# A change to a kernel

A Trainium2 kernel in Tile for eight cores. Each change is traced through the code before it is run; then its result is given, and at the end why.

## The inputs

From the reference program:

~~~python
kernel_name = 'mk_sandwich_d1_jaxref_r8_aa481d'
_drawn_inputs = setup_float32
def setup_float32(seed: int=0):
    np.random.seed(seed)
    _w = jnp.asarray
    def _L0_attn_setup():
        import jax, jax.numpy as jnp
        import numpy as np
        B, N, C = (2, 256, 128)
        H = 16
        D = C // H
        key = jax.random.key(0)
        ks = jax.random.split(key, 5)
        s = 0.02
        return {'x': jax.random.normal(ks[0], (B, N, C), dtype=jnp.float32), 'qkv_w': jax.random.normal(ks[1], (C, 3 * C), dtype=jnp.float32) * s, 'qkv_b': jax.random.normal(ks[2], (3 * C,), dtype=jnp.float32) * s, 'proj_w': jax.random.normal(ks[3], (C, C), dtype=jnp.float32) * s, 'proj_b': jax.random.normal(ks[4], (C,), dtype=jnp.float32) * s}
    _L0_attn_in = _L0_attn_setup()
    def _L0_ffn_setup():
        import jax, jax.numpy as jnp
        import numpy as np
        D_IN, D_HID = (128, 512)
        def _ternary(key, shape):
            return jax.random.randint(key, shape, -1, 2).astype(jnp.float32)
        def _tlin(x, w, s):
            return jnp.einsum('bsi,oi->bso', x, w) * s
        key = jax.random.key(0)
        ks = jax.random.split(key, 12)
        inv = lambda fan: 1.0 / np.sqrt(fan).astype(np.float32)
        return {'x': jax.random.normal(ks[0], (4, 256, D_IN), dtype=jnp.float32), 'w1_w': _ternary(ks[1], (D_HID, D_IN)), 'w1_s': jax.random.uniform(ks[2], (D_HID,), dtype=jnp.float32) * inv(D_IN), 'w2_w': _ternary(ks[3], (D_HID, D_IN)), 'w2_s': jax.random.uniform(ks[4], (D_HID,), dtype=jnp.float32) * inv(D_IN), 'h1_w': _ternary(ks[5], (D_HID, D_HID)), 'h1_s': jax.random.uniform(ks[6], (D_HID,), dtype=jnp.float32) * inv(D_HID), 'h2_w': _ternary(ks[7], (D_HID, D_HID)), 'h2_s': jax.random.uniform(ks[8], (D_HID,), dtype=jnp.float32) * inv(D_HID), 'w3_w': _ternary(ks[9], (D_IN, D_HID)), 'w3_s': jax.random.uniform(ks[10], (D_IN,), dtype=jnp.float32) * inv(D_HID)}
    _L0_ffn_in = _L0_ffn_setup()
    _d = {'L0_attn_x': _L0_attn_in['x'], 'L0_attn_qkv_w': _L0_attn_in['qkv_w'], 'L0_attn_qkv_b': _L0_attn_in['qkv_b'], 'L0_attn_proj_w': _L0_attn_in['proj_w'], 'L0_attn_proj_b': _L0_attn_in['proj_b'], 'L0_ffn_w1_w': _L0_ffn_in['w1_w'], 'L0_ffn_w1_s': _L0_ffn_in['w1_s'], 'L0_ffn_w2_w': _L0_ffn_in['w2_w'], 'L0_ffn_w2_s': _L0_ffn_in['w2_s'], 'L0_ffn_h1_w': _L0_ffn_in['h1_w'], 'L0_ffn_h1_s': _L0_ffn_in['h1_s'], 'L0_ffn_h2_w': _L0_ffn_in['h2_w'], 'L0_ffn_h2_s': _L0_ffn_in['h2_s'], 'L0_ffn_w3_w': _L0_ffn_in['w3_w'], 'L0_ffn_w3_s': _L0_ffn_in['w3_s']}
    _x0 = _d['L0_attn_x']
    _d['L0_attn_x'] = jax.random.normal(jax.random.fold_in(jax.random.key(0), 1), (16, 512, 128), dtype=_x0.dtype)
    del _x0
    return _d
def setup_float32(seed=0):
    import zlib
    import numpy as np
    out = dict(_drawn_inputs(seed))
    spreads = {}
    factors = {}
    for name, (base, spread) in spreads.items():
        noise = np.random.default_rng([zlib.crc32(name.encode()), seed]).standard_normal(out[name].shape)
        drawn = base * np.exp(spread * noise) if base else spread * noise
        out[name] = jnp.asarray(drawn.astype(out[name].dtype))
    for name, factor in factors.items():
        out[name] = (out[name] * factor).astype(out[name].dtype)
    return out
def setup_inputs():
    return {k: jnp.asarray(v).astype(jnp.bfloat16) for k, v in setup_float32(0).items()}
~~~

## The kernel

This version passes the check below. Parts that the changes do not touch are left out, as marked.

~~~python
import numpy as np
import concourse.bass as bass
import concourse.tile as tile
from concourse import mybir
from concourse.libnrt import PhysicalAddress
from concourse.replica_groups import get_cc_xor_peer_info
from concourse.libnrt import get_dma_mask_from_physical, logical_to_physical_core_id
from concourse.masks import make_identity
F32 = mybir.dt.float32
BF = mybir.dt.bfloat16
I32 = mybir.dt.int32
AF = mybir.ActivationFunctionType
OP = mybir.AluOpType
ET = mybir.EngineType
AX = mybir.AxisListType
P = 128
C = 128
H = 16
D = 8
EPS = 1e-5
SCALE = float(D) ** -0.5
# ... lines 22 to 28 stand in the diff
        self.deps = [d for d in deps if d is not None]
        self.frees = list(frees)
# ... lines 31 to 37 stand in the diff
    def add(self, *a, **k):
        op = Op(*a, **k)
        op.id = len(self.ops)
        self.ops.append(op)
        return op
# ... lines 43 to 49 stand in the diff
        banks = [()] * n
        wait = [len(o.deps) for o in self.ops]
        users = [[] for _ in range(n)]
        for o in self.ops:
            for d in o.deps:
                users[d.id].append(o)
        pending = {}
        def admit(o):
            e = o.eng[0]
# ... lines 59 to 65 stand in the diff
                admit(o)
        order = []
        while pending:
            tail = self.last is not None and end[self.last.id] is not None
            cand = {}
            got = {}
            for r, o in pending.values():
                start = r
                for e in o.eng:
                    if free[e] > start:
                        start = free[e]
                if o.need:
                    if o.need not in got:
                        got[o.need] = self.pick(o.need, avail, tail)
                    bk = got[o.need]
# ... lines 81 to 88 stand in the diff
                first = min(c)[0]
                x = min((y for y in c if y[0] <= first + 120), key=lambda y: (y[1], y[0], y[2]))
                limit = x[0] + (x[3].dur + x[3].cols * 0.7) * 0.6
                soon = [y for y in c if y[1] < x[1] - 5 and y[0] < limit]
                if soon:
# ... lines 94 to 98 left out
            start, _, k, o = pick
            del pending[k]
            if o.need:
                banks[k] = got[o.need]
                for b in banks[k]:
                    avail[b] = None
            dur = o.dur
            e = o.eng[0]
            if o.table and o.table != table:
                table = o.table
# ... lines 109 to 122 stand in the diff
                if not wait[u.id]:
                    admit(u)
        if len(order) < n:
            return None
        return end, order, banks
    def run(self, t0, prio=None):
        end, order, banks = self.plan(t0, prio or [o.prio for o in self.ops])
        for o in order:
            o.banks = banks[o.id]
        for o in order:
            o.fn(*([o.banks] if o.need else []))
    @staticmethod
    def pick(need, avail, tail):
        if need == "pair2":
            ks = sorted((k for k in range(3) if avail[2 * k] is not None and avail[2 * k + 1] is not None),
                        key=lambda k: max(avail[2 * k], avail[2 * k + 1]))
# ... lines 139 to 141 left out
        kind, n = need
        pool = (6, 7) if kind == "m" and not tail else range(8)
        bs = sorted((b for b in pool if avail[b] is not None), key=lambda b: avail[b])
        if kind == "m" and tail and len(bs) < 4:
# ... lines 146 to 149 left out
def kernel(tc, ins, outs):
    nc = tc.nc
    x_in = ins["L0_attn_x"]
    out = outs[0]
    import contextlib
    es = contextlib.ExitStack()
    with es:
# ... lines 157 to 163 stand in the diff
        solo = [psum.tile([P, 512], F32, name=f"solo{k}", offset=2048 * k) for k in range(8)]
        def bank(b, shape=None, dt=F32):
            v = early[b - 8][:] if b >= 8 else solo[b][:]
            if dt == BF:
                v = v.bitcast(BF)
# ... lines 169 to 174 left out
            return v[:, 0:size].rearrange(f"p ({' '.join(names)}) -> p {' '.join(names)}", **dict(zip(names[1:], shape[1:])))
        es.enter_context(tc.manual_schedule(engines={ET.Activation, ET.PE, ET.DVE, ET.Pool}))
        x_sb = [cst.tile([P, 2, 2, C], BF, name=f"x{b}") for b in range(2)]
        wqkv = cst.tile([P, 384], BF, name="wqkv")
        brow0 = cst.tile([1, 384], BF, name="brow0")
        bvB = cst.tile([P, 128], BF, name="bvB")
        pbB = cst.tile([P, 128], BF, name="pbB")
        projw = cst.tile([P, 128], BF, name="projw")
# ... lines 183 to 185 left out
        nc.sync.dma_start(out=brow0[:], in_=qkvb[:].unsqueeze(0))
        nc.sync.dma_start(out=x_sb[1][:], in_=x_in[1, :, :].rearrange("(u p t) c -> p u t c", u=2, t=2))
        nc.sync.dma_start(out=bvB[:], in_=qkvb[256:384].unsqueeze(0).broadcast_to([P, 128]))
        nc.sync.dma_start(out=pbB[:], in_=ins["L0_attn_proj_b"][:].unsqueeze(0).broadcast_to([P, 128]))
        wnat = {}
        snat = {}
        for nm, o, i in (("w1", 512, 128), ("w2", 512, 128), ("h1", 512, 512), ("h2", 512, 512), ("w3", 128, 512)):
            oc = o // P
            wnat[nm] = cst.tile([P, oc, i], BF, name=f"wn_{nm}")
            snat[nm] = cst.tile([P, oc], BF, name=f"sn_{nm}")
            nc.sync.dma_start(out=wnat[nm][:], in_=ins[f"L0_ffn_{nm}_w"][:, :].rearrange("(p oc) i -> p oc i", oc=oc))
            nc.sync.dma_start(out=snat[nm][:], in_=ins[f"L0_ffn_{nm}_s"][:].rearrange("(p oc) -> p oc", oc=oc))
            if nm == "w2":
                nc.sync.dma_start(out=projw[:], in_=ins["L0_attn_proj_w"][:, :])
        ident = cst.tile([P, P], BF, name="ident")
# ... lines 201 to 206 stand in the diff
        nc.vector.memset(one_row[:], 1.0)
        epsc = cst.tile([P, 1], F32, name="epsc")
        nc.vector.memset(epsc[:], EPS)
        warm = cst.tile([1, 1], F32, name="warm")
        nc.scalar.activation(warm[:], one1[:], AF.Sqrt)
        onec = cst.tile([P, 1], BF, name="onec")
        nc.vector.memset(onec[:], 1.0)
        wqk = cst.tile([P, 2, 4, P], BF, name="wqk")
        nc.vector.memset(wqk[:], 0.0)
        brow = cst.tile([1, 2, 4, P], BF, name="brow")
        nc.vector.memset(brow[:], 0.0)
        nc.vector.memset(brow[:, 1, :, :].rearrange("p j (i e) -> p (j i) e", i=4)[:, :, D:D + 1], 1.0)
        negmax = [cst.tile([P, 4, 512], BF, name=f"negmax{b}") for b in range(2)]
        vaug = [cst.tile([P, 4, H, 32], BF, name=f"vaug{b}") for b in range(2)]
        nc.gpsimd.memset(negmax[0][:].rearrange("p j q -> p (j q)").bitcast(F32), 0.0)
        serial = [0]
        class Norm:
            def __init__(self, n):
                serial[0] += 1
                k = serial[0]
                self.n = n
                self.st = cst.tile([P, n, 6], F32, name=f"st{k}")
                self.mv = cst.tile([P, n, 2], F32, name=f"mv{k}")
                self.ve = cst.tile([P, n, 1], F32, name=f"ve{k}")
                self.r = cst.tile([P, n, 1], F32, name=f"rs{k}")
            def stats(self, srcs):
                for k, v in enumerate(srcs):
                    nc.vector.bn_stats(self.st[:, k, :], v)
                for k in range(self.n):
                    nc.vector.bn_aggr(self.mv[:, k, :], self.st[:, k, :])
            def rstd(self):
                nc.gpsimd.tensor_scalar(self.ve[:], self.mv[:, :, 1:2], EPS, None, op0=OP.add)
                nc.gpsimd.tensor_tensor(self.r[:], self.ve[:], nhalf[:, 0:self.n].unsqueeze(2), op=OP.pow)
# ... lines 240 to 247 left out
        xn = [cst.tile([P, 4, C], BF, name=f"xn{b}") for b in range(2)]
        norm0 = [(Norm(2), Norm(2)), Norm(4)]
        def ln_stats(b):
            norm0[b].stats([x_sb[b][:, u, t, :] for u in range(2) for t in range(2)])
        def ln_apply(b):
            for k in range(4):
                nc.vector.tensor_scalar(xn[b][:, k, :], x_sb[b][:, k // 2, k % 2, :], norm0[b].mean(k), norm0[b].rs(k), op0=OP.subtract, op1=OP.mult)
        def ln0_apply(h, ts=(0, 1)):
            for t in ts:
                nc.vector.tensor_scalar(xn[0][:, 2 * h + t, :], x_sb[0][:, h, t, :], norm0[0][h].mean(t), norm0[0][h].rs(t), op0=OP.subtract, op1=OP.mult)
        for h in range(2):
            norm0[0][h].stats([x_sb[0][:, h, t, :] for t in range(2)])
        wsq = cst.tile([P, 256], BF, name="wsq")
        nc.scalar.activation(wsq[:], wqkv[:, 0:256], AF.Square)
        bsq = cst.tile([1, 256], BF, name="bsq")
# ... lines 263 to 275 left out
        fill_wqk(1)
        norm0[0][1].root()
        nc.scalar.activation(warm[:], one1[:], AF.Exp)
        fill_brow(0)
# ... lines 280 to 285 stand in the diff
        hn = cst.tile([1, 32], F32, name="hn")
        norm0[0][0].invert()
        ln0_apply(0)
        nc.vector.tensor_reduce(hn[:], cps.rearrange("p (g e) -> p g e", e=D), axis=AX.X, op=OP.add)
        norm0[0][1].invert()
        hp = cst.tile([1, 16], F32, name="hp")
        nc.vector.tensor_tensor(hp[:], hn[:, 0:16], hn[:, 16:32], op=OP.mult)
        hm = cst.tile([1, 1], F32, name="hm")
        flag = cst.tile([1, 1], I32, name="flag")
        limit = (SAFE / (129.0 * SCALE)) ** 2
        bcol = cst.tile([P, 10], F32, name="bcol")
        bps = bank(7)[:, 0:10]
        qT = [[cst.tile([P, 512], BF, name=f"qT{b}{j}") for j in range(4)] for b in range(2)]
        kT = [[cst.tile([P, 512], BF, name=f"kT{b}{j}") for j in range(4)] for b in range(2)]
        xnTs = [cst.tile([P, 512], BF, name=f"xnT{b}") for b in range(2)]
        ALL = slice(0, 512)
        def turn_x(b, bk, ks=range(4)):
            tp = bank(bk, dt=BF)
            for k in ks:
                nc.tensor.transpose(tp[:, k * P:(k + 1) * P], xn[b][:, k, :], ident[:])
        def turn_x_evac(b, bk, sl=ALL):
            nc.vector.tensor_copy(xnTs[b][:, sl], bank(bk, dt=BF)[:, sl])
        def qk_mm(b, j, which, bk, sl=ALL):
            nc.tensor.matmul(bank(bk)[:, sl], lhsT=wqk[:, which, j, :], rhs=xnTs[b][:, sl], start=True, stop=True)
        def qk_evac(b, j, which, bk, act=False, slow=False, sl=ALL):
            bias = bcol[:, which * 4 + j:which * 4 + j + 1]
            dst = (qT, kT)[which][b][j]
            if act:
                nc.scalar.activation(dst[:, sl], bank(bk)[:, sl], AF.Identity, bias=bias)
            elif which == 0 and not slow:
                nc.vector.scalar_tensor_tensor(dst[:, sl], bank(bk)[:, sl], bias, negmax[b][:, j, sl], op0=OP.add, op1=OP.add)
            else:
                nc.vector.tensor_scalar(dst[:, sl], bank(bk)[:, sl], bias, None, op0=OP.add)
        dense = [cst.tile([P, 512], BF, name=f"dense{w}") for w in range(2)]
        def dense_mm(w, bk):
            nc.tensor.matmul(bank(bk), lhsT=wqkv[:, w * 128:(w + 1) * 128], rhs=xnTs[1][:], start=True, stop=True)
        def dense_evac(w, bk):
            nc.vector.tensor_scalar(dense[w][:], bank(bk), bcol[:, 8 + w:9 + w], None, op0=OP.add)
# ... lines 324 to 328 left out
        def blank(w):
            for j in range(4):
                nc.gpsimd.memset((qT, kT)[w][1][j][:].bitcast(F32), ones_pair if w else 0.0)
        def v_mm(b, bk):
            for k in range(4):
                nc.tensor.matmul(bank(bk)[:, k * P:(k + 1) * P], lhsT=xnTs[b][:, k * P:(k + 1) * P], rhs=wqkv[:, 256:384], start=True, stop=True)
        def v_evac(b, bk):
            nc.vector.tensor_tensor(
                vaug[b][:, :, :, 0:D], bank(bk, (4, H, D)),
# ... lines 338 to 367 left out
        for nm in wnat:
# ... lines 369 to 371 left out
        def scale_weight(nm, a, lo, hi):
            ws, sf = wS[nm]
            if a == 0 and lo == 0:
                nc.gpsimd.tensor_scalar(sf[:], snat[nm][:], 0.5 if nm == "w2" else 1.0, None, op0=OP.mult)
            nc.gpsimd.tensor_scalar(ws[:, a, lo:hi], wnat[nm][:, a, lo:hi], sf[:, a:a + 1], None, op0=OP.mult)
        def turn_weight(nm, g, bk):
            ws = wS[nm][0]
            oc, i = ws.shape[1], ws.shape[2]
            ic = i // P
            for n, (k, a) in enumerate([(k, a) for k in range(ic) for a in range(oc)][g * 8:g * 8 + 8]):
                src = ws[:, a, :].rearrange("p (m c) -> p c m", c=ic)[:, k, :] if ic > 1 else ws[:, a, :]
                nc.tensor.transpose(bank(bk, (8, P), BF)[:, n, :], src, ident[:])
# ... lines 384 to 387 left out
        NU = len(UNITS)
        nq = [P * len(ts) for _, _, ts in UNITS]
# ... lines 390 to 397 left out
        def scores(g, bks):
            u, j, ks = groups[g]
            b, qh, ts = UNITS[u]
            q0 = qh * 256 + ts[0] * P
            n = nq[u]
            for x, kt in enumerate(ks):
                for i in range(4):
                    nc.tensor.matmul(pair[bks[i] // 2][:, bks[i] % 2, :].rearrange("p (k q) -> p k q", q=n)[:, x, :], lhsT=kT[b][j][32 * i:32 * i + 32, kt * P:(kt + 1) * P],
                                     rhs=qT[b][j][32 * i:32 * i + 32, q0:q0 + n],
                                     start=True, stop=True, tile_position=(32 * i, 0))
        def expo(g, c, bks):
            u, j, ks = groups[g]
            pt = ptp.tile([P, 2, len(ks), nq[u]], BF, name="pt")
            nc.scalar.activation(pt[:].rearrange("p h k q -> p h (k q)"), pair[bks[2 * c] // 2][:], AF.Exp, scale=SCALE)
            pts[g, c] = pt
        def units(nm, shape, dt=BF):
            return [cst.tile([P] + shape(len(UNITS[u][2])), dt, name=f"{nm}{u}") for u in range(NU)]
        o_sb = units("o_sb", lambda n: [n, H, D])
        oT = units("oT", lambda n: [n * P])
        oU = units("oU", lambda n: [4, n * P])
        pa = units("pa", lambda n: [n, C], F32)
        x1 = units("x1", lambda n: [n, C], F32)
        xn2 = units("xn2", lambda n: [n, C])
        xn2T = units("xn2T", lambda n: [n * P])
# ... lines 422 to 427 left out
        gT = units("gT", lambda n: [4, n * P])
        hp1 = units("hp1", lambda n: [4, n * P])
        h1 = units("h1", lambda n: [4, n * P])
# ... lines 431 to 433 left out
        def nt(u):
            return range(len(UNITS[u][2]))
        def av(u, j, gs, bk):
# ... lines 437 to 447 left out
        def av_evac(u, j, bk):
            n = len(nt(u))
            po = bank(bk, (n, 4, D + 1))
            rc = rec[u][:, :, 4 * j:4 * j + 4, :]
            nc.vector.reciprocal(rc, po[:, :, :, D:D + 1])
            nc.vector.tensor_tensor(o_sb[u][:, :, 4 * j:4 * j + 4, :], po[:, :, :, 0:D], rc.broadcast_to([P, n, 4, D]), op=OP.mult)
        def avt(u, j, gs, bk):
            b = UNITS[u][0]
            for g in gs:
                for x, kt in enumerate(groups[g][2]):
                    for i in range(4):
                        nc.tensor.matmul(bank(bk)[32 * i:32 * i + 32, 0:nq[u]], lhsT=vaug[b][:, kt, 4 * j + i, :], rhs=pts[g, i // 2][:, i % 2, x, :],
                                         start=(kt == 0), stop=(kt == 3), skip_group_check=True, tile_position=(0, 32 * i))
        def avt_evac(u, j, bk):
            nc.vector.tensor_copy(oU[u][:, j, :], bank(bk)[:, 0:nq[u]])
        def turn_o(u, bk):
            tp = bank(bk, (len(nt(u)), 4, P), BF)
            for t in nt(u):
                for j in range(4):
                    nc.tensor.transpose(tp[:, t, j, :], oU[u][:, j, t * P:(t + 1) * P], ident[:])
        def turn_o_evac(u, bk):
            n = len(nt(u))
            tp = bank(bk, (n, H, 32), BF)
            nc.vector.reciprocal(rec[u][:], tp[:, :, :, D:D + 1])
            nc.vector.tensor_tensor(o_sb[u][:], tp[:, :, :, 0:D], rec[u][:].broadcast_to([P, n, H, D]), op=OP.mult)
# ... lines 473 to 475 left out
        def proj_bias(u, bk):
            for t in nt(u):
                nc.tensor.matmul(bank(bk)[:, t * P:(t + 1) * P], lhsT=one_row[:], rhs=pbB[0:1, :], start=(t == 0), stop=False, skip_group_check=True)
        def proj(u, bk, direct):
            for t in nt(u):
                nc.tensor.matmul(bank(bk)[:, t * P:(t + 1) * P], lhsT=oT[u][:, t * P:(t + 1) * P], rhs=projw[:], start=not direct, stop=True, skip_group_check=direct)
# ... lines 482 to 488 left out
        def nshift(u, nm):
            nc.gpsimd.tensor_tensor(mr[u][:], nm.mv[:, :, 0:1], nm.r[:], op=OP.mult)
            nc.gpsimd.tensor_scalar(mr[u][:], mr[u][:], -1.0, None, op0=OP.mult)
        def out_shift(u, nm):
            nm.rstd()
            nc.gpsimd.tensor_tensor(nm.ve[:], nm.mv[:, :, 0:1], nm.r[:], op=OP.mult)
            nc.gpsimd.tensor_tensor(nm.ve[:], mr[u][:], nm.ve[:], op=OP.subtract)
        def out_scale(u, nm, bk):
            for t in nt(u):
                nc.scalar.activation(y[u][:, t, :], bank(bk)[:, t * P:(t + 1) * P], AF.Identity, bias=nm.ve[:, t, :], scale=nm.rs(t))
        def out_add(u):
            nc.gpsimd.tensor_tensor(yo[u][:], y[u][:], x1[u][:], op=OP.add)
# ... lines 501 to 503 left out
        def turn2(u, src, bk):
            for t in nt(u):
                nc.tensor.transpose(bank(bk, dt=BF)[:, t * P:(t + 1) * P], src(t), ident[:])
        def turn2_evac(u, dst, bk):
            nc.vector.tensor_copy(dst[:], bank(bk, dt=BF)[:, 0:nq[u]])
# ... lines 509 to 511 left out
        def layer_in(w, u, h, bk):
            for o in range(2):
                nc.tensor.matmul(half(u, bk)[:, o, :], lhsT=wT[w][:, 0, 2 * h + o, :], rhs=xn2T[u][:], start=True, stop=True)
        def layer_h(w, src, u, h, os_, is_, bk):
            for o in os_:
                for i in is_:
                    nc.tensor.matmul(half(u, bk)[:, o, :], lhsT=wT[w][:, i, 2 * h + o, :], rhs=src[u][:, i, :],
                                     start=(i == 0 and o == 0), stop=(i == 3), skip_group_check=True)
        def out_mm(u, bk):
            for t in nt(u):
                for i in range(4):
                    nc.tensor.matmul(bank(bk)[:, t * P:(t + 1) * P], lhsT=h2[u][:, i, t * P:(t + 1) * P], rhs=wT["w3"][:, i, 0, :], start=(i == 0), stop=(i == 3))
        def out_center(u, nm, bk):
            for t in nt(u):
                nc.vector.tensor_scalar(y[u][:, t, :], bank(bk)[:, t * P:(t + 1) * P], nm.mean(t), None, op0=OP.subtract)
        def out_final(u, nm):
            for t in nt(u):
                nc.vector.scalar_tensor_tensor(yo[u][:, t, :], y[u][:, t, :], nm.rs(t), x1[u][:, t, :], op0=OP.mult, op1=OP.add)
        slots = []
        for u in range(NU):
            if UNITS[u][:2] not in slots:
                slots.append(UNITS[u][:2])
        gath = [cst.tile([P, 8, 2, C], BF, name=f"gath{s}") for s in range(len(slots))]
        def part(u, r):
# ... lines 536 to 539 left out
        def open_cc():
            cch.append(es.enter_context(tc.collective(replica_groups=[list(range(8))], shared_outs=[g[:] for g in gath], sems=NU)))
        def send(us_):
            cc = cch[0]
            for arm in tc.SwitchCoreId([ET.Pool, ET.SP], n=128):
# ... lines 545 to 547 left out
                if rank == 0:
# ... lines 549 to 552 left out
                    for s, (b, qh) in enumerate(slots):
# ... lines 554 to 557 left out
                        for u in mine:
                            nc.gpsimd.tensor_copy(part(u, 0), yo[u][:])
# ... lines 560 to 562 left out
                else:
                    mask = get_dma_mask_from_physical(arm.pa.phys, rp.phys)
                    for u in us_:
                        cc.remote_dma(part(u, rank), yo[u][:], remote_sem=cc.sems[u], pid=rp.pnc, routing_id=rp.rid, dma_engine_mask=mask)
        LO, HI = slice(0, 256), slice(256, 512)
        for s in range(2):
            for j in range(4):
# ... lines 570 to 576 stand in the diff
        nc.vector.tensor_scalar(flag[:], hm[:], limit, None, op0=OP.is_gt)
        qk_mm(0, 0, 0, 9, LO)
        qk_mm(0, 0, 1, 8, LO)
        qk_evac(0, 0, 1, 8, act=True, sl=LO)
# ... lines 581 to 586 stand in the diff
        pl = Planner()
        n = len(groups)
        def evac(src, dur, fn, prio, eng="DVE", deps=(), which=None):
            k = 0 if which is None else which
            return pl.add(eng, dur, lambda: fn(src.banks[k]), [src] + list(deps), prio, frees=[(src, which)])
# ... lines 592 to 609 stand in the diff
        for j in (2, 3):
            for w in range(2):
                plan_qk(0, j, w, [tx0], 0.4 + j)
        st1 = pl.add("DVE", 1150, lambda: ln_stats(1), [tx0], 8)
        pw1 = pl.add("POOL", 1300, norm0[1].rstd, [st1], 0)
        ap1 = pl.add("DVE", 900, lambda: ln_apply(1), [pw1], 4.5)
        def aug1():
# ... lines 617 to 633 stand in the diff
        for j in range(4):
            ready[1, j] = [settle]
        scaled = {}
        wready = {}
        def plan_weight(nm, prio, step):
            i = wnat[nm].shape[2]
# ... lines 640 to 651 stand in the diff
        plan_weight("h1", 13, 256)
        plan_weight("h2", 15.2, 256)
        plan_weight("w3", 15.3, 256)
        pl.add("POOL", 1500, open_cc, (), 12.6)
# ... lines 656 to 680 stand in the diff
        def plan_unit(u):
            late = u == z
            kind = "late" if late else "m"
            q = (2 if late else 8) + 0.1 * u
# ... lines 685 to 742 stand in the diff
                    e = pl.add("ACT", 50 + 214 * k, lambda h=h, sl=sl: nc.scalar.activation(dst[u][:, sl, :], half(u, a[h].banks[0]), AF.Gelu), [m, a[h]], pr)
                    e.table = "gelu"
                    e.frees = [(a[h], None)]
                    outs_.append(e)
                return outs_
            if u < z - 2:
                es_ = []
                for h, sl in enumerate(HALF):
# ... lines 751 to 757 stand in the diff
                    e.frees = [(a, None)]
                    es_.append(e)
                ge = pl.add("ACT", 95 + 427 * k, lambda: nc.scalar.activation(h1[u][:], hp1[u][:], AF.Gelu), es_ + [last], 15 + u)
                ge.table = "gelu"
                hs = [ge, ge]
            else:
# ... lines 764 to 781 stand in the diff
~~~

## The check

Each version is built for the chip and then run in the instruction-level simulator with its race detector on. The run must end, and the outputs must be finite and agree with the reference within bounds. A version can fail by a data race, a semaphore race, a deadlock, NaN or inf, wrong values, a read of memory that it has not written, or a refusal by the build. The simulator fills memory that was never written with NaN and refuses most reads of bytes that still belong to an earlier tile. Tile gives a tile its slot at its first write; tiles of one tag take their slots in the order in which the code first writes them, while other ready work may be reordered; a deadlock over slots is found when the kernel is built.

## Change 1, to the kernel above

~~~diff
--- before.py
+++ after.py
@@ -22,7 +22,8 @@
 SAFE = 70.0
 UNITS = ((0, 0, (0, 1)), (0, 1, (0, 1)), (1, 0, (0, 1)), (1, 1, (0,)), (1, 1, (1,)))
 class Op:
-    def __init__(self, eng, dur, fn, deps=(), prio=50, cols=0, need=None, frees=()):
+    def __init__(self, eng, dur, fn, deps=(), prio=50, cols=0, need=None, frees=(), mode=0):
+        self.mode = mode
         self.eng = eng if isinstance(eng, tuple) else (eng,)
         self.dur, self.fn, self.prio, self.need = dur, fn, prio, need
         self.cols, self.weight = cols if isinstance(cols, tuple) else (cols, cols)
@@ -31,7 +32,14 @@
         self.banks = ()
         self.table = None
 class Planner:
-    HOP = {"ACT": 230, "DVE": 130, "PE": 130, "POOL": 200, "SP": 200}
+    HOP = {
+        "ACT": {"PE": 197, "DVE": 155, "POOL": 80, "SP": 200, "ACT": 0},
+        "DVE": {"PE": 197, "ACT": 142, "POOL": 70, "SP": 200, "DVE": 60},
+        "PE": {"DVE": 149, "ACT": 190, "POOL": 80, "SP": 200, "PE": 0},
+        "POOL": {"PE": 197, "DVE": 155, "ACT": 180, "SP": 200, "POOL": 0},
+        "SP": {"PE": 200, "DVE": 200, "ACT": 200, "POOL": 200, "SP": 0},
+    }
+    TICKS = {3: 3500, 4: 2500}
     def __init__(self):
         self.ops = []
         self.last = None
@@ -43,7 +51,8 @@
     def plan(self, t0, prio):
         free = dict(t0)
         avail = [t0["PE"]] * 8
-        ticks = {}
+        ticks = dict(self.TICKS)
+        mode = 0
         table = "exp"
         n = len(self.ops)
         end = [None] * n
@@ -59,7 +68,7 @@
             hop = self.HOP[e]
             r = 0
             for d in o.deps:
-                r = max(r, end[d.id] + (hop if d.eng != o.eng else 60 if e == "DVE" else 0))
+                r = max(r, end[d.id] + hop[d.eng[0]])
             pending[o.id] = (r, o)
         for o in self.ops:
             if not wait[o.id]:
@@ -81,8 +90,8 @@
                     if bk is None:
                         continue
                     for b in bk:
-                        if avail[b] + 130 > start:
-                            start = avail[b] + 130
+                        if avail[b] > start:
+                            start = avail[b]
                 cand.setdefault(o.eng[0], []).append((start, prio[o.id], o.id, o))
             pick = None
             for c in cand.values():
@@ -109,14 +118,21 @@
                 dur += 1283
             if e == "PE":
                 t = int(start // 3413)
-                dur += o.cols * (0.513 if ticks.get(t - 1, 0) >= 3060 else 0.833)
-                ticks[t] = ticks.get(t, 0) + o.weight
+                if o.mode != mode:
+                    mode = o.mode
+                    if start - free["PE"] < 108:
+                        dur += 108 - (start - free["PE"])
+                dur += o.cols * ((0.513 if ticks.get(t - 2, 0) >= 3060 else 0.417) if ticks.get(t - 1, 0) >= 3060 else 0.833)
+                for q in range(t, int((start + dur) // 3413) + 1):
+                    part = min(start + dur, (q + 1) * 3413.0) - max(start, q * 3413.0)
+                    if part > 0:
+                        ticks[q] = ticks.get(q, 0) + o.weight * part / dur
             end[k] = start + dur
             for x in o.eng:
                 free[x] = end[k]
             for f, which in o.frees:
                 for b in ([banks[f.id][which]] if which is not None else banks[f.id]):
-                    avail[b] = end[k]
+                    avail[b] = end[k] + self.HOP["PE"][e]
             order.append(o)
             for u in users[k]:
                 wait[u.id] -= 1
@@ -157,7 +173,7 @@
         cst = es.enter_context(tc.sbuf_pool(name="cst", bufs=1))
         wk = es.enter_context(tc.sbuf_pool(name="wk", bufs=3))
         sm = es.enter_context(tc.sbuf_pool(name="sm", bufs=6))
-        ptp = es.enter_context(tc.sbuf_pool(name="ptp", bufs=8))
+        ptp = es.enter_context(tc.sbuf_pool(name="ptp", bufs=10))
         psum = es.enter_context(tc.psum_pool(name="psum", bufs=1))
         pair = [psum.tile([P, 2, 512], F32, name=f"pair{k}", offset=4096 * k) for k in range(3)]
         early = [psum.tile([P, 512], F32, name=f"early{k}", offset=8192 + 2048 * k) for k in range(2)]
@@ -201,6 +217,11 @@
         make_identity(nc, ident[:])
         nhalf = cst.tile([P, 4], F32, name="nhalf")
         nc.gpsimd.memset(nhalf[:], -0.5)
+        rest = cst.tile([P, P], BF, name="rest")
+        nc.vector.memset(rest[:], 0.0)
+        def spin(n):
+            for _ in range(n):
+                nc.tensor.matmul(bank(0)[:, 0:P], lhsT=rest[:], rhs=rest[:], start=True, stop=True)
         one1 = cst.tile([1, 1], BF, name="one1")
         nc.vector.memset(one1[:], 1.0)
         one_row = cst.tile([1, P], BF, name="one_row")
@@ -280,6 +301,7 @@
         fill_brow(1)
         nc.gpsimd.memset(vaug[0][:].rearrange("p k h e -> p (k h e)").bitcast(F32), 0.0)
         nc.gpsimd.memset(vaug[0][:, :, :, D:D + 1], 1.0)
+        spin(25)
         cps = bank(8)[0:1, 0:256]
         nc.tensor.matmul(cps, lhsT=onec[:], rhs=wsq[:], start=True, stop=False)
         nc.tensor.matmul(cps, lhsT=one1[:], rhs=bsq[:], start=False, stop=True)
@@ -570,7 +592,9 @@
                 nc.tensor.matmul(bps[:, s * 4 + j:s * 4 + j + 1], lhsT=brow[:, s, j, :], rhs=one1[:], start=True, stop=True)
         for w in range(2):
             nc.tensor.matmul(bps[:, 8 + w:9 + w], lhsT=brow0[:, w * 128:(w + 1) * 128], rhs=one1[:], start=True, stop=True)
+        spin(2)
         turn_x(0, 6, (0, 1))
+        spin(5)
         turn_x_evac(0, 6, LO)
         nc.vector.reduce_max(hm[:], hp[:], axis=AX.X)
         nc.vector.tensor_copy(bcol[:], bps)
@@ -581,6 +605,7 @@
         ln0_apply(1, (0,))
         qk_evac(0, 0, 0, 9, sl=LO)
         ln0_apply(1, (1,))
+        spin(7)
         unsafe = nc.values_load(flag[0:1, 0:1], engines=[ET.PE, ET.DVE], min_val=0, max_val=1)
         turn_x(0, 6, (2,))
         row_max(0)
@@ -592,18 +617,18 @@
         ready = {}
         vready = {}
         def plan_qk(b, j, w, dep, prio):
-            m = pl.add("PE", 20, lambda bks: qk_mm(b, j, w, bks[0]), dep, prio, cols=512, need=("m", 1))
+            m = pl.add("PE", 0, lambda bks: qk_mm(b, j, w, bks[0]), dep, prio, cols=512, need=("m", 1))
             ready.setdefault((b, j), []).append(evac(m, 660, lambda bk: qk_evac(b, j, w, bk), prio))
         def plan_v(b, dep, prio):
-            m = pl.add("PE", 20, lambda bks: v_mm(b, bks[0]), dep, prio, cols=512, need=("m", 1))
+            m = pl.add("PE", 0, lambda bks: v_mm(b, bks[0]), dep, prio, cols=512, need=("m", 1))
             vready[b] = evac(m, 602, lambda bk: v_evac(b, bk), prio)
         ready[0, 0] = []
         tx0 = pl.add("PE", 0, lambda bks: turn_x(0, bks[0], (3,)), (), 0.02, cols=128, need=("m", 1))
         tx0 = evac(tx0, 200, lambda bk: turn_x_evac(0, bk, HI), 0)
         half0 = {}
         for w in (1, 0):
-            m = pl.add("PE", 20, lambda bks, w=w: qk_mm(0, 0, w, bks[0], HI), [tx0], 0.05 + 3 * (1 - w), cols=256, need=("m", 1))
-            half0[w] = evac(m, 330, lambda bk, w=w: qk_evac(0, 0, w, bk, sl=HI), 0.05 + 3 * (1 - w))
+            m = pl.add("PE", 0, lambda bks, w=w: qk_mm(0, 0, w, bks[0], HI), [tx0], 0.05 + 3 * (1 - w), cols=256, need=("m", 1))
+            half0[w] = evac(m, 396, lambda bk, w=w: qk_evac(0, 0, w, bk, sl=HI), 0.05 + 3 * (1 - w))
         plan_qk(0, 1, 0, [tx0], 0.1)
         plan_qk(0, 1, 1, [tx0], 0.2)
         plan_v(0, [tx0], 0.3)
@@ -617,17 +642,17 @@
             nc.gpsimd.memset(vaug[1][:].rearrange("p k h e -> p (k h e)").bitcast(F32), 0.0)
             nc.gpsimd.memset(vaug[1][:, :, :, D:D + 1], 1.0)
         va1 = pl.add("POOL", 1300, aug1, (), 1.2)
-        nm1 = [pl.add("POOL", 1300, lambda w=w: blank(w), (), 1 + 0.1 * w) for w in range(2)]
+        nm1 = [pl.add("POOL", 964, lambda w=w: blank(w), (), 1 + 0.1 * w) for w in range(2)]
         def arm1(bks):
             row_max(1)
         rm1 = pl.add(("PE", "DVE"), 700, arm1, [ap1] + nm1, 5, need=("m", 2))
         rm1.frees = [(rm1, None)]
-        tx1 = pl.add("PE", 20, lambda bks: turn_x(1, bks[0]), [rm1], 5, cols=512, need=("m", 1))
+        tx1 = pl.add("PE", 0, lambda bks: turn_x(1, bks[0]), [rm1], 5, cols=512, need=("m", 1))
         tx1e = evac(tx1, 331, lambda bk: turn_x_evac(1, bk), 5)
         plan_v(1, [tx1e, va1], 6.9)
         dn = []
         for w in range(2):
-            m = pl.add("PE", 20, lambda bks, w=w: dense_mm(w, bks[0]), [tx1e], 6 + w, cols=512, need=("m", 1))
+            m = pl.add("PE", 0, lambda bks, w=w: dense_mm(w, bks[0]), [tx1e], 6 + w, cols=512, need=("m", 1))
             dn.append(evac(m, 660, lambda bk, w=w: dense_evac(w, bk), 6 + w))
         sp = [pl.add("SP", 1600, lambda j=j, w=w: spread(j, w), [dn[w]], j) for j in range(4) for w in range(2)]
         settle = pl.add("SP", 2500, lambda: None, sp, 10)
@@ -640,12 +665,12 @@
             ops = []
             for a in range(wnat[nm].shape[1]):
                 for lo in range(0, i, step):
-                    ops.append(pl.add("POOL", 60 + 4 * step, lambda a=a, lo=lo: scale_weight(nm, a, lo, lo + step), (), prio))
+                    ops.append(pl.add("POOL", 254 + 2.5 * step + (0 if a or lo else 283), lambda a=a, lo=lo: scale_weight(nm, a, lo, lo + step), ops[:1], prio))
             wready[nm] = []
             count = wnat[nm].shape[1] * i // P
             for g in range((count + 7) // 8):
                 n = min(8, count)
-                t = pl.add("PE", 20, lambda bks, g=g: turn_weight(nm, g, bks[0]), ops, prio, cols=128 * n, need=("m", 1))
+                t = pl.add("PE", 0, lambda bks, g=g: turn_weight(nm, g, bks[0]), ops, prio, cols=128 * n, need=("m", 1))
                 wready[nm].append(evac(t, 62 + 67 * n, lambda bk, g=g: turn_weight_evac(nm, g, bk), prio))
         plan_weight("w1", 11, 128)
         plan_weight("w2", 12, 128)
@@ -656,25 +681,28 @@
         S = {}
         E = {}
         A = {}
+        V = {}
         for g in range(n):
             u, j, ks = groups[g]
             b = UNITS[u][0]
-            S[g] = pl.add("PE", 220, lambda bks, g=g: scores(g, bks), ready[b, j] + [S.get(g - 1)] + ([half0[1]] if j == 0 and b == 0 and g else []) + ([half0[0]] if j == 0 and b == 0 and u else []), 0, cols=(512, 512), need="pair2")
+            S[g] = pl.add("PE", 0, lambda bks, g=g: scores(g, bks), ready[b, j] + [S.get(g - 1)] + ([half0[1]] if j == 0 and b == 0 and g else []) + ([half0[0]] if j == 0 and b == 0 and u else []), 0, cols=(512, 512), need="pair2", mode=1)
             E[g] = []
             for c in range(2):
                 prev = E[g][0] if c else (E[g - 1][1] if g else None)
-                e = pl.add("ACT", 904, lambda g=g, c=c: expo(g, c, S[g].banks), [S[g], prev], 1)
+                e = pl.add("ACT", 904, lambda g=g, c=c: expo(g, c, S[g].banks), [S[g], prev, V.get(g - 5)], 1)
                 e.frees = [(S[g], 2 * c), (S[g], 2 * c + 1)]
                 E[g].append(e)
             if g + 1 == n or groups[g + 1][:2] != (u, j):
                 gs = [k for k in range(n) if groups[k][:2] == (u, j)]
                 ready_ = [E[k][c] for k in gs for c in range(2)] + [vready[b]]
                 if u == z:
-                    m = pl.add("PE", 100 + 27 * 8 * nq[u] // P, lambda bks, u=u, j=j, gs=gs: av(u, j, gs, bks[0]), ready_, 1, cols=(0, 144 * nq[u] // P), need=("m", 1))
+                    m = V[g] = pl.add("PE", 390, lambda bks, u=u, j=j, gs=gs: av(u, j, gs, bks[0]), ready_, 1, cols=(0, 144 * nq[u] // P), need=("m", 1))
                     A[u, j] = evac(m, 330, lambda bk, u=u, j=j: av_evac(u, j, bk), 1)
                 else:
-                    m = pl.add("PE", 220, lambda bks, u=u, j=j, gs=gs: avt(u, j, gs, bks[0]), ready_, 1, cols=4 * nq[u], need=("m", 1))
+                    m = V[g] = pl.add("PE", 0, lambda bks, u=u, j=j, gs=gs: avt(u, j, gs, bks[0]), ready_, 1, cols=4 * nq[u], need=("m", 1), mode=2)
                     A[u, j] = evac(m, 65 + 134 * nq[u] // P, lambda bk, u=u, j=j: avt_evac(u, j, bk), 1)
+                for k in gs:
+                    V[k] = m
         last = E[n - 1][1]
         pl.last = last
         done = {}
@@ -685,58 +713,58 @@
             k = len(nt(u))
             ready_ = [A[u, j] for j in range(4)]
             if not late:
-                t = pl.add("PE", 30, lambda bks: turn_o(u, bks[0]), ready_, q, cols=512 * k, need=(kind, 1))
-                ready_ = [evac(t, 260 + 170 * k, lambda bk: turn_o_evac(u, bk), q)]
-            t = pl.add("PE", 30, lambda bks: turn2(u, lambda t: o_sb[u][:, t, :, :].rearrange("p h e -> p (h e)"), bks[0]), ready_, q, cols=128 * k, need=(kind, 1))
-            t = evac(t, 200, lambda bk: turn2_evac(u, oT[u], bk), q)
+                t = pl.add("PE", 0, lambda bks: turn_o(u, bks[0]), ready_, q, cols=512 * k, need=(kind, 1))
+                ready_ = [evac(t, 261 + 233 * k, lambda bk: turn_o_evac(u, bk), q)]
+            t = pl.add("PE", 0, lambda bks: turn2(u, lambda t: o_sb[u][:, t, :, :].rearrange("p h e -> p (h e)"), bks[0]), ready_, q, cols=128 * k, need=(kind, 1))
+            t = evac(t, 65 + 67 * k, lambda bk: turn2_evac(u, oT[u], bk), q)
             if late:
-                p0 = pl.add("PE", 30, lambda bks: proj_bias(u, bks[0]), [A[u, 0], last], 2.5, cols=128 * k, need=(kind, 1))
-                p = pl.add("PE", 30, lambda: proj(u, p0.banks[0], True), [t, p0], q, cols=128 * k)
+                p0 = pl.add("PE", 0, lambda bks: proj_bias(u, bks[0]), [A[u, 0], last], 2.5, cols=128 * k, need=(kind, 1))
+                p = pl.add("PE", 0, lambda: proj(u, p0.banks[0], True), [t, p0], q, cols=128 * k)
             else:
-                p = pl.add("PE", 30, lambda bks: proj(u, bks[0], False), [t], q, cols=128 * k, need=(kind, 1))
+                p = pl.add("PE", 0, lambda bks: proj(u, bks[0], False), [t], q, cols=128 * k, need=(kind, 1))
             na, nb, ny = Norm(k), Norm(k), Norm(k)
             if late:
-                st = pl.add("DVE", 300 * k, lambda: na.stats([bank(p0.banks[0])[:, t * P:(t + 1) * P] for t in nt(u)]), [p], q)
+                st = pl.add("DVE", 202 + 200 * k, lambda: na.stats([bank(p0.banks[0])[:, t * P:(t + 1) * P] for t in nt(u)]), [p], q)
             else:
-                c = evac(p, 335, lambda bk: nc.vector.tensor_tensor(pa[u][:], bank(bk, (k, C)), pbB[:].unsqueeze(1).broadcast_to([P, k, C]), op=OP.add), q)
-                st = pl.add("DVE", 300 * k, lambda: na.stats([pa[u][:, t, :] for t in nt(u)]), [c], q)
+                c = evac(p, 69 + 133 * k, lambda bk: nc.vector.tensor_tensor(pa[u][:], bank(bk, (k, C)), pbB[:].unsqueeze(1).broadcast_to([P, k, C]), op=OP.add), q)
+                st = pl.add("DVE", 269 + 202 * k, lambda: na.stats([pa[u][:, t, :] for t in nt(u)]), [c], q)
             w = pl.add("POOL", 780 if k == 1 else 960, na.rstd, [st], 0)
             if late:
                 x = evac(p0, 260 * k, lambda bk: resid(u, na, lambda t: bank(bk)[:, t * P:(t + 1) * P]), q, deps=[w, p])
             else:
                 x = pl.add("DVE", 260 * k, lambda: resid(u, na, lambda t: pa[u][:, t, :]), [w], q)
-            st = pl.add("DVE", 360 * k, lambda: nb.stats([x1[u][:, t, :] for t in nt(u)]), [x], q)
+            st = pl.add("DVE", 202 + 200 * k, lambda: nb.stats([x1[u][:, t, :] for t in nt(u)]), [x], q)
             wa = w
             w = pl.add("POOL", 780 if k == 1 else 960, nb.rstd, [st], 0)
             ap = pl.add("DVE", 260 * k, lambda: apply2(u, nb), [w], q)
             if late:
                 rc = pl.add("DVE", 400 * k, lambda: recenter(u, na), [ap], 22)
             else:
-                rc = pl.add("POOL", 500, lambda: nshift(u, na), [wa], 22)
-            t = pl.add("PE", 30, lambda bks: turn2(u, lambda t: xn2[u][:, t, :], bks[0]), [ap], q, cols=128 * k, need=(kind, 1))
-            xt = evac(t, 200, lambda bk: turn2_evac(u, xn2T[u], bk), q)
+                rc = pl.add("POOL", 427, lambda: nshift(u, na), [wa], 22)
+            t = pl.add("PE", 0, lambda bks: turn2(u, lambda t: xn2[u][:, t, :], bks[0]), [ap], q, cols=128 * k, need=(kind, 1))
+            xt = evac(t, 65 + 67 * k, lambda bk: turn2_evac(u, xn2T[u], bk), q)
             q = (3 if late else 16 + u if u < z - 1 else 14)
             half_us = []
             if late:
                 for h, sl in enumerate(HALF):
-                    m = pl.add("PE", 20, lambda bks, h=h: layer_in("w1", u, h, bks[0]), [xt] + wready["w1"], q, cols=256 * k, need=("late", 1))
+                    m = pl.add("PE", 0, lambda bks, h=h: layer_in("w1", u, h, bks[0]), [xt] + wready["w1"], q, cols=256 * k, need=("late", 1))
                     tt = pl.add("ACT", 50 + 214 * k, lambda m=m, sl=sl: nc.scalar.activation(th[u][:, sl, :], half(u, m.banks[0]), AF.Tanh, scale=0.5), [m], 0)
                     half_us.append(evac(m, 65 + 268 * k, lambda bk, sl=sl: nc.vector.scalar_tensor_tensor(
                         us[u][:, sl, :], th[u][:, sl, :], 1.0, half(u, bk), op0=OP.add, op1=OP.mult), q, deps=[tt]))
             else:
                 es_ = []
                 for h, sl in enumerate(HALF):
-                    m = pl.add("PE", 20, lambda bks, h=h: layer_in("w1", u, h, bks[0]), [xt] + wready["w1"], q - 0.5, cols=256 * k, need=("m", 1))
+                    m = pl.add("PE", 0, lambda bks, h=h: layer_in("w1", u, h, bks[0]), [xt] + wready["w1"], q - 0.5, cols=256 * k, need=("m", 1))
                     es_.append(evac(m, 65 + 268 * k, lambda bk, sl=sl: nc.vector.tensor_copy(a_sb[u][:, sl, :], half(u, bk)), q - 0.5))
                 tt = pl.add("ACT", 95 + 427 * k, lambda: nc.scalar.activation(th[u][:], a_sb[u][:], AF.Tanh, scale=0.5), es_, 0)
                 gt = pl.add("DVE", 65 + 535 * k, lambda: nc.vector.scalar_tensor_tensor(us[u][:], th[u][:], 1.0, a_sb[u][:], op0=OP.add, op1=OP.mult), [tt], q)
                 half_us = [gt, gt]
             gs = []
             for h, sl in enumerate(HALF):
-                m = pl.add("PE", 20, lambda bks, h=h: layer_in("w2", u, h, bks[0]), ([xt] if late else half_us) + wready["w2"], q, cols=256 * k, need=(kind, 1))
+                m = pl.add("PE", 0, lambda bks, h=h: layer_in("w2", u, h, bks[0]), ([xt] if late else half_us) + wready["w2"], q, cols=256 * k, need=(kind, 1))
                 gs.append(evac(m, 65 + 268 * k, lambda bk, sl=sl: nc.vector.tensor_tensor(gT[u][:, sl, :], half(u, bk), us[u][:, sl, :], op=OP.mult), q, deps=[half_us[h]]))
             def direct(w, src, dst, sdeps, pr):
-                a = [pl.add("PE", 20, lambda bks, h=h: layer_h(w, src, u, h, range(2), range(2), bks[0]), [sdeps[0], last] + wready[w], pr + 0.01 * h, cols=512 * k, need=("late", 1)) for h in range(2)]
+                a = [pl.add("PE", 0, lambda bks, h=h: layer_h(w, src, u, h, range(2), range(2), bks[0]), [sdeps[0], last] + wready[w], pr + 0.01 * h, cols=512 * k, need=("late", 1)) for h in range(2)]
                 outs_ = []
                 for h, sl in enumerate(HALF):
                     m = pl.add("PE", 0, lambda h=h: layer_h(w, src, u, h, range(2), range(2, 4), a[h].banks[0]), [a[h]] + sdeps, pr - 0.02 + 0.01 * h, cols=512 * k)
@@ -751,7 +779,7 @@
                     m = None
                     for o in range(2):
                         if o == 0:
-                            m = a = pl.add("PE", 20, lambda bks, h=h: layer_h("h1", gT, u, h, [0], range(4), bks[0]), gs + wready["h1"], q + 1.5, cols=512 * k, need=("m", 1))
+                            m = a = pl.add("PE", 0, lambda bks, h=h: layer_h("h1", gT, u, h, [0], range(4), bks[0]), gs + wready["h1"], q + 1.5, cols=512 * k, need=("m", 1))
                         else:
                             m = pl.add("PE", 0, lambda h=h, a=a: layer_h("h1", gT, u, h, [1], range(4), a.banks[0]), [a], q + 1.4, cols=512 * k)
                     e = pl.add("DVE", 65 + 268 * k, lambda a=a, sl=sl: nc.vector.tensor_copy(hp1[u][:, sl, :], half(u, a.banks[0])), [a, m], q)
@@ -764,18 +792,18 @@
                 hs = direct("h1", gT, h1, gs, 4 if late else 15.5 + u)
             h2s = direct("h2", h1, h2, hs, 5 if late else 15 + u)
             pr = 6 if late else 14.5 + u
-            m = pl.add("PE", 20, lambda bks: out_mm(u, bks[0]), h2s + wready["w3"], pr, cols=512 * k, need=("late", 1))
-            st = pl.add("DVE", 300 * k, lambda: ny.stats([bank(m.banks[0])[:, t * P:(t + 1) * P] for t in nt(u)]), [m], pr)
+            m = pl.add("PE", 0, lambda bks: out_mm(u, bks[0]), h2s + wready["w3"], pr, cols=512 * k, need=("late", 1))
+            st = pl.add("DVE", 202 + 200 * k, lambda: ny.stats([bank(m.banks[0])[:, t * P:(t + 1) * P] for t in nt(u)]), [m], pr)
             if not late:
-                w = pl.add("POOL", (960 if k > 1 else 780) + 500, lambda: out_shift(u, ny), [st, rc], 0)
-                c = evac(m, 170 * k, lambda bk: out_scale(u, ny, bk), pr, eng="ACT", deps=[w])
-                return pl.add("POOL", 80 + 130 * k, lambda: out_add(u), [c, x], pr)
+                w = pl.add("POOL", 1434 if k > 1 else 1269, lambda: out_shift(u, ny), [st, rc], 0)
+                c = evac(m, 344 * k, lambda bk: out_scale(u, ny, bk), pr, eng="ACT", deps=[w])
+                return pl.add("POOL", 139 + 270 * k, lambda: out_add(u), [c, x], pr)
             w = pl.add("POOL", 780, ny.rstd, [st], 0)
-            c = evac(m, 300 * k, lambda bk: out_center(u, ny, bk), pr, deps=[st])
+            c = evac(m, 260 * k, lambda bk: out_center(u, ny, bk), pr, deps=[st])
             f = pl.add("DVE", 260 * k, lambda: out_final(u, ny), [c, w, rc], pr)
             return f
         fin = [plan_unit(u) for u in range(NU)]
         half_n = NU // 2
         pl.add("POOL", 2200, lambda: send(range(half_n)), fin[:half_n], 60)
         pl.add("POOL", 2200, lambda: send(range(half_n, NU)), fin, 60)
-        pl.run({"PE": 15250, "ACT": 15000, "DVE": 15100, "POOL": 13200, "SP": 13200})
+        pl.run({"PE": 14900, "ACT": 14800, "DVE": 14945, "POOL": 17941, "SP": 13200})
~~~

### Trace

1. Hunks in order.
   - `Op` gains `mode`. `HOP` becomes a table by engine pair and `TICKS` seeds the clock model.
   - `plan` changes ready times, bank availability and PE durations.
   - `ptp` goes from 8 to 10 slots.
   - `rest` ([P,P] BF) and `spin` are new; `spin` writes `bank(0)[:, 0:P]`.
   - `spin(25)` stands before `cps`, `spin(2)` and `spin(5)` around `turn_x(0, 6, (0, 1))`, and `spin(7)` before `values_load`.
   - Many durations change. `scale_weight` ops gain `ops[:1]`; expo ops gain `V.get(g - 5)`; `V` is new. Start times in `pl.run` change.

2. `HOP` lookups. `hop[d.eng[0]]` needs all five keys in each row, and each row has PE, DVE, ACT, POOL and SP. For `rm1`, on `("PE","DVE")`, `e` is "PE" and a successor on PE reads `HOP["PE"]["PE"]` = 0. `avail[b] = end[k] + self.HOP["PE"][e]` is reached with `e` as ACT, DVE or PE, all present. No key error.

3. Clock model. `ticks` is a copy of the class dict. Could `o.weight * part / dur` divide by zero, now that many bases are 0? With `dur` = 0, `part` is `start - start` = 0 and `if part > 0` skips the division. These numbers choose only the order and, through `avail`, the banks; whether any order is safe depends on the dependencies.

4. Expo dependency. `V[g]` is set at the last group of a (u, j), then `for k in gs: V[k] = m`. With nq = 256, a group's 512 columns hold two key tiles, so a (u, j) takes two groups; with nq = 128 it takes one.
   - At g = 0 to 4, `V.get` gives None, which Op's filter `if d is not None` drops.
   - At g = 5 it asks for V[0], set when g = 1 was planned. At the last g, V[g-5] was set likewise.
   - Slots: each group first-writes two `pt` tiles, so g = 5 writes tiles 10 and 11, which take the slots of tiles 0 and 1, read by V[0]. The new edge puts those readers ahead in program order, which is what ten slots need.
   - A planner cycle? V[0] needs E[0], E[1], `vready` and one of banks 6 and 7. None of these waits on E[5]. No cycle here.

5. `pt` size. 2 × 2 × 256 × 2 bytes = 2 KiB per slot, and 2 × 4 × 128 × 2 is the same. Growth is 4 KiB plus 256 bytes for `rest`. The total cannot be formed from the printed lines.

6. `ops[:1]`. The first op gets an empty list and the others depend on it, so `sf`, written under `a == 0 and lo == 0`, is planned before its other readers.

7. `spin` operands. `rest` is BF in SBUF, memset by DVE before the first `spin`; Tile makes PE wait. The output is 128 fp32 columns in one bank, legal for TensorE, with `start=True, stop=True`. Nobody reads the product. Inside the prologue the neighbours on PE write `bank(8)`, `bank(7)` and `bank(6)`, all other banks, and the Trainium skill's PSUM page says matmuls complete in program order. So there is no conflict of values or banks here.

8. Which tile does `spin` write? `bank(b)` returns `early[b - 8][:] if b >= 8 else solo[b][:]`, so it is `solo[0]`, at offset 0, 2048 bytes. `pair[0]` is a separate tile at offset 0 of 4096 bytes and covers the same bank. Question: in what order do the tiles over one bank get their bytes?
   - Banks 4 and 5 carry three tiles: `early[k]` at 8192 + 2048k, `pair[2]` at 8192, and `solo[4]`, `solo[5]`. `early[0]` has the same shape, dtype and offset as `solo[4]`, so a separate name serves only lifetime: early, then pair, then solo.
   - In the old code, every printed use of `bank` ahead of the planner takes 6, 7, 8 or 9. The planner gives "m" ops `(6, 7)` until `tail`, that is, until `last` (the final expo) is planned. "late" ops come behind `last`: `direct` and `proj_bias` list it, and unit z's `turn2` needs `A[z, 3]`, hence the last exps. So `solo[0]` to `solo[5]` were first written only after every score and exp on the pairs.

9. With the change, `solo[0]` is first written by `spin(25)`, so it holds bank 0 from the prologue. A tile is released only after all its accessors, and its release is what lets an overlapping tile take the bytes.
   - First trip: `scores(0, bks)` asks `pick("pair2")`. All `avail` start equal, and the sort over k = 0, 1, 2 is stable, so `pair[0]` is at the front. Even if the elided return differs, two of three pairs are used for the four row tiles, and later groups rotate by `avail`.
   - The first PE write to `pair[0]` must then wait for the release of `solo[0]`.

10. Does `solo[0]` have an accessor after `pair[0]`? In the tail, the "late" pool is `range(8)` sorted by `avail`, so the longest-free bank is taken first. The tail holds `proj_bias`, two turns, four `layer_in` banks for unit z, two `direct` calls of two banks for each of units z-2 to z, one `h2` direct call for each earlier unit, and an `out_mm` per unit. That rotates through eight banks several times, so bank 0 is written and read there through `solo[0]`.

11. The resulting cycle. `pair[0]`'s first matmul waits for `solo[0]`'s last tail access. The PE write that this access reads stands behind that matmul on PE, since `manual_schedule` lists ET.PE and the planner emits in its own order. It also needs `last`, which needs exps from `pair[0]`. If no tail op picked bank 0, the release would follow `spin(7)` and nothing would block; step 10 makes that unlikely. The other reading, that fixed-offset tiles are ordered by bytes alone, would leave `early` without a purpose. The lines of the pool's implementation are not printed.

12. Remaining places. The duration edits and `rc`, `w` and `c` costs leave lambdas and dependencies as they were. `mode=1` and `mode=2` touch only `dur`. The `POOL` start of 17941 delays planned Pool work without dropping an edge.

13. Weighing. The single serious finding is `solo[0]` made live before `pair[0]` while it is used again in the tail: a slot wait that closes on itself, expected when the kernel is built. Values, operands and the `pt` edge held. The forecast is a deadlock; the doubt left is whether fixed-offset tiles follow the release rule.

Verdict before the run: it deadlocks (chance of passing: 17 in 100).

### Result

The version deadlocked.

~~~text
concourse.bass_interp.DeadlockException: Deadlock detected!
Tile pair0_109 (needed by I-678, InstMatmult from kernel.py::427) is waiting for a slot of tag 'offset=0 bytes=4096 bufs=1 align_bytes=32' of pool 'psum' (bufs=1); live tiles on the bytes of that tag's free slots: solo0_114.
If tiles on the same bytes must be live at the same time, give one of them other bytes, for example with offset= or a larger ring window.
Core 0, ins I-679, InstMatmult from kernel.py::427 deadlocked waiting for instruction I-678, InstMatmult from kernel.py::427 to start in instruction I-679
Core 0, ins I-680, InstMatmult from kernel.py::427 deadlocked waiting for instruction I-679, InstMatmult from kernel.py::427 to start in instruction I-680
Core 0, ins I-684, InstMatmult from kernel.py::427 deadlocked waiting for instruction I-683, InstMatmult from kernels/tile_own_8
~~~

## Trying a fix

Steps 9 to 11 found it: `solo0_114` is the tile of `spin`, and I-678 is the `scores` matmul waiting for `pair0_109`. The filler needs a tile last used before planning. `bank(8)` is one; its prologue values are already evacuated at each later `spin`.

~~~diff
--- before.py
+++ after.py
@@ -222,5 +222,5 @@
         def spin(n):
             for _ in range(n):
-                nc.tensor.matmul(bank(0)[:, 0:P], lhsT=rest[:], rhs=rest[:], start=True, stop=True)
+                nc.tensor.matmul(bank(8)[:, 0:P], lhsT=rest[:], rhs=rest[:], start=True, stop=True)
         one1 = cst.tile([1, 1], BF, name="one1")
         nc.vector.memset(one1[:], 1.0)
~~~

`solo[0]` is again first written in the tail, and `early[0]` ends with `spin(7)`, ahead of planned scores on `pair[2]`. `spin(25)` precedes `cps`; `spin(2)` and `spin(5)` follow the `hn` read; `spin(7)` follows the ACT evacuation of bank 8. A left-out reader of bank 8 would be harmed. Ten `pt` slots and the new planned order remain untested behind the deadlock, but their edges look sound. Chance of passing: 83 in 100.

The patched version passed the check.

The run confirms that the deadlock is gone, with the ten `pt` slots, the new order and the filler matmuls kept; the patched version was not run on a chip. It cures the fault. That "`early[0]` ends with `spin(7)`" rested partly on left-out lines. That the filler "needs a tile last used before planning" is stricter than the rule: `solo[6]` and `solo[7]` share bytes with no `pair` or `early` tile and could not meet this deadlock, though a filler there would have to spare the prologue values in those banks. The patch adds two waits: `spin(2)` now waits for the `hn` reduction and `spin(7)` for the ACT read of bank 8. No hunk was tested alone.

## Why change 1 failed

The rule that decides the case comes from the message: two tiles of the pool on the same bytes are not live together, and the later one waits until the earlier one is released, which comes only after its last access.

Before the change nothing printed wrote `solo[0]` in the prologue. The calls of `bank` there use 6 to 9, the scores use the pairs, and planned work of kind `m` stays on `(6, 7)` until the tail.

On a chip. The build stops while the instructions are being ordered, so no program exists and nothing reaches a chip.

The trace in hindsight. The forecast was right, and by the real cause. Steps 8 to 11 decided it.

Step 7's list of neighbouring banks is incomplete: `qk_mm(0, 0, 0, 9, LO)`, between `spin(5)` and `spin(7)`, writes `bank(9)`. That is `early[1]`, also not bank 0, so the step's conclusion stands. Recounted: ten `pt` slots against tiles 10 and 11 at g = 5, 2048 bytes per slot, four `layer_in` banks for unit z.

Step 9's choice of `pair[0]` leaned on the left-out return of `pick`, and step 10's use of bank 0 in the tail was a likelihood. The message confirms the first and fits the second without naming the access. It settles the doubt of steps 11 and 13: tiles at fixed offsets do wait for a release. The trace named no second fault, and the patched version, which passed, showed none.

To carry over. When a change adds an early write through one of several tiles laid over the same PSUM bytes, check which tile the helper returns, and whether that tile is used again after another tile on those bytes must be written.
